# A change to a kernel

A Trainium2 kernel in raw Bass. Each change is traced through the code before it is run; then its result is given, and at the end why.

## The inputs

From the reference program:

~~~python
kernel_name = 'mk_gnn_preln_d4_gnn_r8_08bdc2'
~~~

The reference program's inputs, by name, type and shape:

~~~text
x: float32 [12500, 128]
src: int32 [212500]
dst: int32 [212500]
edge_attr_16: float32 [212500, 16]
L0_gnn_W1: float32 [128, 128]
L0_gnn_a_src1: float32 [4, 32]
L0_gnn_a_dst1: float32 [4, 32]
L0_gnn_b1: float32 [128]
L0_gnn_W2: float32 [128, 128]
L0_gnn_a_src2: float32 [1, 128]
L0_gnn_a_dst2: float32 [1, 128]
L0_gnn_b2: float32 [128]
L1_gnn_eW1: float32 [272, 128]
L1_gnn_eb1: float32 [128]
L1_gnn_eW2: float32 [128, 128]
L1_gnn_eb2: float32 [128]
L1_gnn_nW1: float32 [256, 128]
L1_gnn_nb1: float32 [128]
L1_gnn_nW2: float32 [128, 128]
L1_gnn_nb2: float32 [128]
L2_gnn_W1: float32 [128, 128]
L2_gnn_b1: float32 [128]
L2_gnn_g1: float32 [128]
L2_gnn_be1: float32 [128]
L2_gnn_W2: float32 [128, 128]
L2_gnn_b2: float32 [128]
L2_gnn_g2: float32 [128]
L2_gnn_be2: float32 [128]
L2_gnn_Wf: float32 [128, 128]
L2_gnn_bf: float32 [128]
L3_gnn_gamma: float32 [128]
L3_gnn_beta: float32 [128]
L3_gnn_W_self: float32 [128, 128]
L3_gnn_W_neigh: float32 [128, 128]
L3_gnn_b: float32 [128]
~~~

## The kernel

This version passes the check below. Parts that the changes do not touch are left out, as marked.

~~~python
from contextlib import ExitStack
import concourse.bass as bass
from concourse import mybir
F32 = mybir.dt.float32
I32 = mybir.dt.int32
BF16 = mybir.dt.bfloat16
ALU = mybir.AluOpType
ACT = mybir.ActivationFunctionType
AX_X = mybir.AxisListType.X
P = 128
N = 12500
E = 212500
D = 128
NT = (N + P - 1) // P
NP = NT * P
WIN = NP + P
ROW = 1664
G = ROW // P
K = G * P
EP = K * P
LAST = E - (P - 1) * ROW
GRP = 7
GW = GRP * P
NG = NT // GRP
HALF = 8
EI = K // (2 * HALF)
KE = (E + P - 1) // P
BT = 32
NBT = K // BT
# ... lines 30 to 35 stand in the diff
BW = P
NB = NP // BW
RW = D + 4
RQ = 4
KT = 1764
LR = 8
NT_B = (KT + P - 1) // P
NQ = KT // RQ
RB = K // HALF
FILL, FILL_AT_ONCE = 7, 6
class Signal:
    def __init__(self, sem, at):
        self.sem, self.at = sem, at
    def after(self, n):
        return n + self.at
    def passed(self, n):
        self.at += n
def build(nc, t, out, stop=99):
    ctx = ExitStack()
    with ctx:
        ctx.enter_context(nc.allow_non_contiguous_dma(reason="columns of one element a row, all short"))
# ... lines 57 to 59 left out
        def sig(name, lead=LEAD):
            signals.append(Signal(ctx.enter_context(nc.semaphore(name)), lead))
            return signals[-1]
# ... lines 63 to 68 left out
        ald_e = dram("ald_e", (K * HEADS, P))
# ... lines 70 to 75 left out
        base_d = dram("base_d", (NT_B * P,), I32)
        part_d = dram("part_d", (P, NP))
        dst_d = dram("dst_d", (K, P), I32)
        attr_d = dram("attr_d", (EP, 16))
        whole_rows = [dram(f"whole_rows{a}", (NP + 2 * K, D)) for a in range(2)]
        eb_i_d = dram("eb_i_d", (G, P), I32)
        piece_d = dram("piece_d", (2 * K,), I32)
# ... lines 83 to 86 left out
        same_d = dram("same_d", (P, ROW))
# ... lines 88 to 90 left out
        srcT = sb("srcT", [P, K + BT], I32)
        locT = sb("locT", [P, K])
        ebi = sb("ebi", [1, K], I32)
# ... lines 94 to 102 left out
        piece_idx = sb("piece_idx", [P, 2 * G], I32)
        bcol = sb("bcol", [P, 8])
        idx = sb("idx", [P, 2 * HALF], I32)
        first_at = sb("first_at", [P, 1], I32)
        start_i = sb("start_i", [P, NT], I32)
# ... lines 108 to 110 left out
        st6 = sb("st6", [P, 5 * P])
# ... lines 112 to 117 left out
        def hslot(n):
            return hs[:, n * ROW:(n + 1) * ROW]
        def fslot(n):
            return F[:, n * ROW:(n + 1) * ROW]
        row = lambda ap: ap.rearrange("(a n) -> a n", a=1)
# ... lines 123 to 127 left out
        summed = sig("summed")
# ... lines 129 to 134 left out
        achain = sig("achain")
        loads = sig("loads")
        loads2 = sig("loads2")
        stores = sig("stores")
        pe_a = sig("pe_a")
        pe_b = sig("pe_b")
        pe_c = sig("pe_c")
        act_a = sig("act_a")
        act_b = sig("act_b")
        act_c = sig("act_c")
        dve_a = sig("dve_a")
        dve_b = sig("dve_b")
        dve_c = sig("dve_c")
        brought = sig("brought")
        pe_t, pe_z, pe_m, pe_d = (sig(n) for n in ("pe_t", "pe_z", "pe_m", "pe_d"))
        turned_in, z2_ready, h1_ready, msg_ready, slot_ready, slot_picked, counted = (
            sig(n) for n in ("turned_in", "z2_ready", "h1_ready", "msg_ready", "slot_ready", "slot_picked", "counted"))
        pe_s = sig("pe_s")
        win_in = [sig(f"win_in{a}", 0) for a in range(LR)]
        packed, turned, loc_rows, softmax_step, exped, w_turned, w_ready, ends_kept, pieces_kept, ald_in = (
            sig(n) for n in ("packed", "turned", "loc_rows", "softmax_step", "exped", "w_turned", "w_ready", "ends_kept",
# ... lines 156 to 161 stand in the diff
                                    "row"))
        tallied, totals, begun, chained = (sig(n) for n in ("tallied", "totals", "begun", "chained"))
        p_in = [sig(f"p_in{b}") for b in range(2)]
        base_found, base_out = sig("base_found"), sig("base_out")
        loc_in, wins_in, attr_in = ([sig(f"{n}{a}", 0) for a in range(3)] for n in ("loc_in", "wins_in", "attr_in"))
        hot_ready, attr_turned, attrT_in, u_made, u_out, loc_packed, edge_clear, rec_clear, lns_in, normed_in = (
            sig(n) for n in ("hot_ready", "attr_turned", "attrT_in", "u_made", "u_out", "loc_packed", "edge_clear", "rec_clear",
                             "lns_in", "normed_in"))
        order_in = sig("order_in")
        index_in = [sig(f"index_in{n}") for n in range(2)]
        fetched = [[sig(f"fetched{n}_{m}") for m in range(4)] for n in range(2)]
        weights_in, rows_read, starts_ready, sent_back, tile_heads, ends_in_rows, own_counts = (
            sig(n) for n in ("weights_in", "rows_read", "starts_ready", "sent_back", "tile_heads", "ends_in_rows", "own_counts"))
        ex_zero, dve_p, act_c2 = (sig(n) for n in ("ex_zero", "dve_p", "act_c2"))
        spread = sig("spread", 0)
        picked = sig("picked", 0)
        half_in = [sig(f"half_in{b}", 0) for b in range(2)]
        half_out = [sig(f"half_out{b}") for b in range(2)]
        more_in = [sig(f"more_in{b}") for b in range(4)]
        def linker(eng, s=chain):
            def link(ins):
# ... lines 183 to 192 left out
        dstI, srcI = hslot(0).bitcast(I32), hslot(1).bitcast(I32)
        dstF, srcF, locF = hslot(2), hslot(3), hslot(4)
        same = hslot(6)
        used = [7 * ROW]
# ... lines 197 to 200 left out
        tally_h, tally_x, tile_idx = in_slot7(NT), in_slot7(NT), in_slot7(NT).bitcast(I32)
        heads_T, beyond = in_slot7(P).bitcast(I32), in_slot7(2)
# ... lines 203 to 206 left out
        ends_flat, piece_no, piece_to, piece_i = small(0), small(1), small(2), small(3).bitcast(I32)
# ... lines 208 to 212 left out
        rows = wk[:, 28 * P:28 * P + 2 * GRP * P].bitcast(I32)
        first_f = st6[:, P:P + G]
        first_i, lo_i, lo_f, hi_f = (st6[:, P + 16 * n:P + 16 * n + G] for n in range(1, 5))
# ... lines 216 to 218 left out
        with nc.Block() as block:
            @block.gpsimd
            def _(pool):
                nc.gpsimd.iota(st6[:, 0:P].bitcast(I32), pattern=[[1, P]], base=0, channel_multiplier=0).then_inc(brought.sem, 1)
                nc.gpsimd.iota(sm[:, 0:NT].bitcast(I32), pattern=[[P, NT]], base=0, channel_multiplier=1).then_inc(brought.sem, 1)
                nc.gpsimd.iota(piece_i, pattern=[[1, 2 * G]], base=0, channel_multiplier=2 * G).then_inc(brought.sem, 1)
            @block.sync
            def _(sp):
                sp.wait_ge(dve_b.sem, dve_b.after(4))
                srcf, dstf = t["src"], t["dst"]
                def in_rows(buf, ap, done):
                    for p0, p1 in ((0, 112), (112, 127)):
                        sp.dma_start(buf[p0:p1, :], ap[p0 * ROW:p1 * ROW].rearrange("(p j) -> p j", j=ROW)).then_inc(done.sem, 16)
                    sp.dma_start(buf[127:128, 0:LAST], flat(ap[127 * ROW:E])).then_inc(done.sem, 16)
                in_rows(dstI, dstf, loads)
                sp.dma_start(prevI[1:P, :], dstf[0:127 * ROW].rearrange("(p j) -> p j", j=ROW)[:, ROW - 1:ROW]).then_inc(loads.sem, 16)
                sp.dma_start(idx[0:P - 1, 1:2], dstf[LAST:E].rearrange("(p j) -> p j", j=ROW)[:, ROW - LAST:ROW - LAST + 1]).then_inc(loads.sem, 16)
# ... lines 236 to 240 left out
                sp.dma_start(xs[0:N - (NT - 1) * P, (NT - 1) * D:NT * D], t["x"][(NT - 1) * P:N, :]).then_inc(x_in.sem, 16)
                sp.wait_ge(loads.sem, loads.after(16 * 6))
            @block.scalar
            def _(act):
                act.wait_ge(dve_b.sem, dve_b.after(5))
                act.dma_start(first_W, t["L0_gnn_W1"]).then_inc(weights_in.sem, 16)
                for n, name in enumerate(("L0_gnn_a_src1", "L0_gnn_a_dst1")):
# ... lines 248 to 251 left out
            def _(v):
                link = linker(v)
                v.memset(dstI[96:128, LAST:], N).then_inc(dve_b.sem, 1)
                v.memset(srcI[96:128, LAST:], N).then_inc(dve_b.sem, 1)
# ... lines 256 to 259 left out
                link(v.tensor_copy(iota_row[:, :], st6[:, 0:P].bitcast(I32)))
                link(v.tensor_copy(sm[:, NT:2 * NT], sm[:, 0:NT].bitcast(I32)))
                link(v.tensor_copy(pcol[:, :], sm[:, NT:NT + 1]))
                v.tensor_scalar(bounds, iota_row[:, 0:NB], float(BW), BW - 0.5, ALU.mult, ALU.add)
                v.memset(below[:, 0:1], float(-ROW))
# ... lines 265 to 269 left out
                v.memset(F[:, 0:4 * ROW], 0.0)
# ... lines 271 to 274 left out
                link(v.tensor_copy(first_i.bitcast(I32), first_f))
                link(v.tensor_scalar(lo_i.bitcast(I32), first_i.bitcast(I32), P - 1, None, ALU.bitwise_and))
                link(v.tensor_copy(lo_f, lo_i.bitcast(I32)))
# ... lines 278 to 311 left out
        def row_stats(v, src, q):
            for j in range(GRP):
                c = q * GRP + j
                v.bn_stats(st6[:, bass.ds(c * 6, 6)], src[:, bass.ds(c * D, D)]).then_inc(dve_s.sem, 1)
        def stats_of(v, src, q):
            for j in range(GRP):
                c = q * GRP + j
                v.bn_stats(st6[:, c * 6:c * 6 + 6], src[:, c * D:(c + 1) * D]).then_inc(dve_s.sem, 1)
        def mean_and_rstd(v, act_done, stats_here=True):
            st = st6[:, 0:NT * 6].rearrange("p (i s) -> p i s", s=6)
            col = lambda n: st[:, :, n:n + 1].rearrange("p i s -> p (i s)")
# ... lines 323 to 326 left out
            v.tensor_tensor(a, col(1), col(4), ALU.add)
            v.tensor_tensor(b, col(1), col(4), ALU.subtract)
            link(v.tensor_tensor(rstd[:, :], col(2), col(5), ALU.add))
# ... lines 330 to 339 left out
        def norm_on_act(act, src, dst, q, func, done):
            for c in range(q * GRP, (q + 1) * GRP):
                last = act.activation(dst[:, c * D:(c + 1) * D], src[:, c * D:(c + 1) * D], func,
                                      scale=rstd[:, c:c + 1], bias=nmr[:, c:c + 1])
            last.then_inc(done.sem, 1)
        def layer_norm(src, dst, have_stats=False, next_stats=False, loading=()):
            on_dve = [] if next_stats else [q for q in range(NG) if q % 2]
            with nc.Block() as block:
# ... lines 348 to 354 left out
                def _(v):
                    if not have_stats:
                        with v.Fori(0, NG) as i:
                            row_stats(v, src, i)
                    mean_and_rstd(v, act_a)
                    for n, q in enumerate(on_dve):
                        sg, dg = (group(a[:, q * GW:(q + 1) * GW]) for a in (src, dst))
# ... lines 362 to 365 left out
                    if next_stats:
                        for q in range(NG):
                            v.wait_ge(act_c.sem, act_c.after(q + 1))
                            for j in range(GRP):
                                c = q * GRP + j
                                last = v.bn_stats(st6[:, c * 6:c * 6 + 6], dst[:, c * D:(c + 1) * D])
                                last.then_inc(dve_s.sem, 1)
                @block.scalar
                def _(act):
# ... lines 375 to 377 left out
                    for q in range(NG):
                        if q not in on_dve:
                            norm_on_act(act, src, dst, q, ACT.Relu, act_c)
# ... lines 381 to 392 left out
        def rows_of(table, q):
            at_q = slice(q * GW, (q + 1) * GW) if isinstance(q, int) else bass.ds(q * GW, GW)
            return table[at_q, 0:D].rearrange("(i p) f -> p i f", p=P)
        def project(weight, table, from_f=False, bias=None, scale=False, init_f=False, al=None, heads=0,
# ... lines 397 to 403 left out
            with nc.Block() as block:
# ... lines 405 to 448 left out
                if al is not None:
                    @block.gpsimd
                    def _(pool):
                        for i in range(NT):
                            n = min(P, N + 1 - i * P)
                            if i % GRP == 0:
                                pool.wait_ge(dve_b.sem, dve_b.after(i // GRP + 1))
                            pool.indirect_dma_start(ex, bass.IndirectOffsetOnAxis(start_i[0:n, i:i + 1], 0),
# ... lines 457 to 508 left out
                def _(sp):
# ... lines 510 to 515 left out
                    for q in range(NG):
# ... lines 517 to 519 left out
                        if al is not None:
                            sp.dma_start(table[q * GW:(q + 1) * GW, :].rearrange("(i p) f -> p i f", p=P), in_rows(q % 2))\
                                .then_inc(half_out[q % 2].sem, 16)
                        else:
                            sp.dma_start(rows_of(table, q), group(ost[q % 2])).then_inc(half_out[q % 2].sem, 16)
# ... lines 525 to 549 left out
        QUAD = 4
# ... lines 551 to 558 left out
        def first_nodes(k0):
            return nc.values_load_multi_w_load_instructions(
                ebi[0:1, k0:k0 + HALF], engines=[mybir.EngineType.DVE], min_val=0, max_val=NP,
                skip_runtime_bounds_check_because="dst holds node numbers")[1]
# ... lines 563 to 566 left out
        index_lists = [ald[0:QUAD, n * P:(n + 1) * P].bitcast(I32) for n in range(2)]
        single_rows = [st6[:, 0:QUAD * P], wk[:, 34 * P:38 * P]]
        def fetch_rows(eng, engine, table, quads, n, between=None):
            for m, g in enumerate(quads):
                if m > 0:
                    eng.wait_ge(summed.sem, summed.after(quads[m - 1] + 1))
                eng.dma_start(index_lists[n], t["src"][g * QUAD * P:(g + 1) * QUAD * P].rearrange("(u e) -> u e", e=P))\
                    .then_inc(index_in[n].sem, 16)
                eng.wait_ge(index_in[n].sem, index_in[n].after(16 * (m + 1)))
                for u in range(QUAD):
                    for e0 in range(0, P, HALF):
                        at_row = nc.values_load_multi_w_load_instructions(
                            index_lists[n][u:u + 1, e0:e0 + HALF], engines=[engine], min_val=0, max_val=N,
                            skip_runtime_bounds_check_because="src holds node numbers")[1]
                        for e in range(HALF):
                            eng.dma_start(single_rows[n][e0 + e:e0 + e + 1, u * P:(u + 1) * P], table[bass.ds(at_row[e], 1), 0:D])\
# ... lines 583 to 585 left out
        def aggregate(table, loading=(), pe_beside=None, dve_beside=None, act_program=None, last_load=None):
            NH, NQD, NBK, W4 = K // HALF, K // QUAD, 6, QUAD * P
            tiles_of = lambda g: min(QUAD, KE - g * QUAD)
            singles = [BY_SP, () if act_program is not None else BY_ACT]
            gathers_in = lambda g: 0 if any(g in quads for quads in singles) else tiles_of(g)
            gathered_upto = lambda g: 16 * sum(gathers_in(h) for h in range(g % 4, g + 1, 4))
            zeros = wk[0:1, 4 * HALF * P:4 * HALF * P + W4 // 2].bitcast(BF16)
            with nc.Block() as block:
                @block.sync
                def _(sp):
                    for dst, src in loading:
                        sp.dma_start(dst, src).then_inc(loads.sem, 16)
                    fetch_rows(sp, mybir.EngineType.SP, table, singles[0], 0, last_load)
# ... lines 599 to 601 left out
                def _(pool):
                    for g in range(NQD):
                        if g % 2 == 0 and g >= 4:
                            pool.wait_ge(summed.sem, summed.after(g - 2))
                        for u in range(gathers_in(g)):
                            k = g * QUAD + u
                            pool.indirect_dma_start(gbuf[g % 4 * QUAD + u], None, table, bass.IndirectOffsetOnAxis(srcT[:, edges_of(k)], 0))\
                                .then_inc(gathered[g % 4].sem, 16)
                @block.tensor
                def _(pe):
                    for g in range(NQD):
                        if g % 2 == 0:
                            ahead = nc.values_load_multi_w_load_instructions(
                                ebi[0:1, g * QUAD:(g + 2) * QUAD], engines=[mybir.EngineType.PE], min_val=0, max_val=3 * P,
                                skip_runtime_bounds_check_because="dst holds every node in order")[1]
# ... lines 617 to 624 left out
                        for n, quads in enumerate(singles):
                            if g in quads:
                                m = quads.index(g)
# ... lines 628 to 631 left out
                        for u in range(tiles_of(g)):
                            j = (g * QUAD + u) % (2 * HALF)
                            at = g % NBK * W4
                            to = PS[:, at:at + P] if u == 0 else PS[:, bass.ds(ahead[g % 2 * QUAD + u] + at, P)]
                            last = pe.matmul(to, rows[u], onehot[j], start=False, stop=u == tiles_of(g) - 1, skip_group_check=True)
                        last.then_inc(summed.sem, 1)
# ... lines 638 to 641 left out
                else:
                    @block.scalar
                    def _(act):
                        fetch_rows(act, mybir.EngineType.Activation, table, singles[1], 1)
                @block.vector
                def _(v):
                    def make(h):
                        if h >= 2:
                            v.wait_ge(summed.sem, summed.after(2 * h - 2))
# ... lines 651 to 656 left out
                    for g in range(NQD):
                        if g % 8 == 0:
                            starts = nc.values_load_multi_w_load_instructions(
                                ebi[0:1, g * QUAD:(g + 8) * QUAD:QUAD], engines=[mybir.EngineType.DVE], min_val=0, max_val=NP,
                                skip_runtime_bounds_check_because="dst holds node numbers")[1]
                        cols = F[:, bass.ds(starts[g % 8], W4)]
                        v.wait_ge(summed.sem, summed.after(g + 1))
# ... lines 664 to 670 left out
            for a, s in enumerate(gathered[0:4]):
                s.passed(16 * sum(gathers_in(g) for g in range(a, NQD, 4)))
            for n, quads in enumerate(singles):
                index_in[n].passed(16 * len(quads))
                for m in range(len(quads)):
                    fetched[n][m].passed(16 * QUAD * P)
            summed.passed(NQD)
# ... lines 678 to 680 left out
        def attention(heads, table, ald_table, ex, whole_rows, next_columns=None, fills=None, sums_from=None):
            R = heads * BT
            TW = D + heads
            HALF_ROW = ROW // 2
            held = [F[:, h * ROW:(h + 1) * ROW] for h in range(heads)]
            same = F[:, ROW * HEADS:ROW * (HEADS + 1)]
            raw = [F[:, ROW * (HEADS + 1):ROW * (HEADS + 1) + HALF_ROW * heads], wk[:, P:P + HALF_ROW * heads]]
            alh = wk[:, 0:heads]
            gt = [hs[:, s * BT * TW:(s + 1) * BT * TW].rearrange("p (j f) -> p j f", f=TW) for s in range(2)]
# ... lines 690 to 695 left out
            pack_al, pack_loc, loc_r, ald_r, z, t1, p_r, w_r, same_r = (in_wk(P) for _ in range(9))
            md, cut_r, w_c, ends = in_wk(2 * P), in_wk(P + 1), in_wk(P), in_wk(NBT * 4)
            m_r, d_r = md[:, 0:P], md[:, P:2 * P]
            heads_of = lambda a: a[:, 0:R].rearrange("p (h j) -> p h j", j=BT)
            w_psum = lambda s: bank(6 + s, P)
            def gather(pool, n, j):
                pool.indirect_dma_start(gt[n % 2][:, j, :], None, table,
                                        bass.IndirectOffsetOnAxis(srcT[:, n * BT + j:n * BT + j + 1], 0)).then_inc(half_in[n % 2].sem, 16)
            with nc.Block() as block:
                @block.gpsimd
                def _(pool):
                    pool.indirect_dma_start(alh, None, ald_table,
                                            bass.IndirectOffsetOnAxis(first_at[:, 0:1], 0)).then_inc(picked.sem, 16)
                    for j in range(BT):
                        gather(pool, 0, j)
                @block.scalar
                def _(act):
                    for m in range(2):
                        act.dma_start(raw[m], ex.rearrange("(p m j) h -> m p (j h)", p=P, m=2)[m]).then_inc(ald_in.sem, 16)
                @block.sync
                def _(sp):
                    sp.dma_start(same, same_d).then_inc(loads2.sem, 16)
                    rows = ald_e[0:K * heads, :].rearrange("(g u h j) c -> u h j g c", u=P // BT, h=heads, j=BT)
                    for h in range(heads):
                        sp.wait_ge(dve_a.sem, dve_a.after(h + 1))
                        for u in range(P // BT):
                            sp.dma_start(rows[u, h], held[h][u * BT:(u + 1) * BT, :].rearrange("j (g c) -> j g c", c=P))\
                                .then_inc(stores.sem, 16)
                    sp.wait_ge(stores.sem, stores.after(16 * heads * (P // BT)))
                @block.vector
                def _(v):
                    v.wait_ge(loads2.sem, loads2.after(16))
                    v.wait_ge(picked.sem, picked.after(16))
                    v.wait_ge(ald_in.sem, ald_in.after(32))
# ... lines 730 to 734 left out
                            ins = v.tensor_tensor_scan(held[h][:, at], same[:, at], ad, start, ALU.mult, ALU.add)
                            if m == 0:
                                ins.then_inc(dve_b.sem, 1)
                                v.wait_ge(dve_b.sem, dve_b.after(h + 1))
                            else:
                                ins.then_inc(dve_a.sem, 1)
            loads2.passed(16)
            picked.passed(16)
            ald_in.passed(32)
            dve_a.passed(heads)
            dve_b.passed(heads)
            stores.passed(16 * heads * (P // BT))
            MASKS, SUMMED_AL, LOGITS, MAX, SHIFTED, SUM, WEIGHTS, STEPS = 2, 3, 4, 6, 7, 9, 11, 11
            QH = BT // HALF
            QB = BT // QUAD
            RING = 3
            NATTR = 50
            ATTR = E // NATTR
            FILLS = KT // (FILL * FILL_AT_ONCE)
            ZW = 396
# ... lines 755 to 763 stand in the diff
                            act.wait_ge(turned.sem, turned.after(n * 2))
                        act.copy(heads_of(pack_loc), locT[:, n * BT:(n + 1) * BT].unsqueeze(1).broadcast_to([P, heads, BT]))\
                            .then_inc(packed.sem, 1)
                        act.wait_ge(turned.sem, turned.after(n * 2 + 1))
                        if n > 0:
                            act.wait_ge(softmax_step.sem, softmax_step.after((n - 1) * STEPS + MASKS))
                        act.copy(loc_r[0:R, :], bank(4, P)[0:R, :]).then_inc(loc_rows.sem, 1)
# ... lines 771 to 776 stand in the diff
                                 md[0:R, :].rearrange("p (w c) -> p w c", c=P)[:, :, 0:P:P - 1]).then_inc(ends_kept.sem, 1)
                        for g in range(n * QB, (n + 1) * QB):
                            act.wait_ge(summed.sem, summed.after(g + 1))
                            act.copy(kept.rearrange("p (e k) -> p k e", e=2)[:, g * QUAD:(g + 1) * QUAD, :],
                                     in_bank(g).rearrange("p (j c) -> p j c", c=P)[:, :, 0:P:P - 1]).then_inc(pieces_kept.sem, 1)
                @block.gpsimd
                def _(pool):
                    for n in range(1, NBT):
                        for h in range(QH):
# ... lines 786 to 798 stand in the diff
                                         t["edge_attr_16"][rows, :].rearrange("(a b) d -> a (b d)", a=10)).then_inc(loads.sem, 16)
                        if fills is not None and n == 0:
                            sp.wait_ge(dve_a.sem, dve_a.after(1))
                            sp.dma_start(fills[0][0:WIN, :].rearrange("(p i) d -> p (i d)", p=P).rearrange("p (m c) -> p m c", c=ZW),
                                         blank.unsqueeze(1).broadcast_to([P, 32, ZW])).then_inc(late_zero.sem, 16)
                        if fills is not None and 1 <= n <= FILLS:
# ... lines 805 to 810 stand in the diff
                    if heads > 1:
                        sp.wait_ge(loads.sem, loads.after(16 * NATTR))
                @block.tensor
                def _(pe):
                    for n in range(NBT):
                        s = n % 2
                        pe.wait_ge(packed.sem, packed.after(2 * n + 1))
                        if n > 0:
                            pe.wait_ge(loc_rows.sem, loc_rows.after(n))
                        pe.transpose(bank(4, P)[0:R, :], pack_loc[:, 0:R], ident[:, :]).then_inc(turned.sem, 1)
                        pe.wait_ge(packed.sem, packed.after(2 * n + 2))
                        if n > 0:
                            pe.wait_ge(softmax_step.sem, softmax_step.after((n - 1) * STEPS + SUMMED_AL))
                        pe.transpose(bank(5, P)[0:R, :], pack_al[:, 0:R], ident[:, :]).then_inc(turned.sem, 1)
                        pe.wait_ge(softmax_step.sem, softmax_step.after(n * STEPS + WEIGHTS))
                        if n > 0:
                            pe.wait_ge(scaled.sem, scaled.after(n * QH - 1))
                        pe.transpose(w_psum(s), w_r, ident[:, :]).then_inc(w_turned.sem, 1)
                        for g in range(n * QB, (n + 1) * QB):
                            if g >= RING:
                                pe.wait_ge(added.sem, added.after((g - RING + 1) * QUAD))
# ... lines 832 to 835 left out
                            for u in range(QUAD):
                                j = g % QB * QUAD + u
                                last = pe.matmul(tile_of(in_bank(g), u), gt[s][:, j, 0:D], onehot[j % (2 * HALF)], start=True, stop=True)
                            last.then_inc(summed.sem, 1)
                @block.vector
                def _(v):
                    v.memset(same_r[0:R, 0:1], 0.0)
# ... lines 843 to 847 left out
                    v.memset(cut_r[0:R, 0:1], -BIG)
                    v.memset(cut_r[0:R, P:P + 1], -BIG)
# ... lines 850 to 854 left out
                    for n in range(NBT):
                        s = n % 2
                        def onehots(h):
                            q = n * QH + h
                            if q >= 2:
                                v.wait_ge(summed.sem, summed.after(2 * q - 2))
# ... lines 861 to 864 left out
                        def scale(h):
                            g4 = gt[s][:, h * HALF:(h + 1) * HALF, 0:D].rearrange("p j (h d) -> p j h d", h=heads)
                            w4 = w_psum(s)[:, 0:R].rearrange("p (h j) -> p j h", j=BT)[:, h * HALF:(h + 1) * HALF, :]
                            v.tensor_tensor(g4, g4, w4.unsqueeze(3).broadcast_to([P, HALF, heads, D // heads]), ALU.mult)\
                                .then_inc(scaled.sem, 1)
                        def add(h):
                            k0 = n * BT + h * HALF
                            first_dst = first_nodes(k0)
                            for j in range(HALF):
                                k = k0 + j
                                cols = F[:, bass.ds(first_dst[j] + 1, P - 2)]
# ... lines 876 to 882 left out
                        def step(ins):
                            steps[0] += 1
                            ins.then_inc(softmax_step.sem, 1)
                            v.wait_ge(softmax_step.sem, softmax_step.after(n * STEPS + steps[0]))
                        v.wait_ge(loc_rows.sem, loc_rows.after(n + 1))
                        step(v.tensor_tensor(same_r[0:R, 1:], loc_r[0:R, 1:], loc_r[0:R, :-1], ALU.is_equal))
                        step(v.tensor_scalar(cut_r[0:R, 1:P], same_r[0:R, 1:], -1.0, BIG, ALU.add, ALU.mult))
                        onehots(0)
                        v.wait_ge(turned.sem, turned.after(2 * n + 2))
                        v.wait_ge(ald_in.sem, ald_in.after((n + 1) * 16))
                        step(v.tensor_tensor(z[0:R, :], bank(5, P)[0:R, :], ald_r[0:R, :], ALU.add))
                        step(v.scalar_tensor_tensor(z[0:R, :], z[0:R, :], SLOPE, z[0:R, :], ALU.mult, ALU.max))
                        step(v.tensor_tensor_scan(t1[0:R, :], cut_r[0:R, 0:P], z[0:R, :], -BIG, ALU.add, ALU.max))
                        if n > 0:
                            v.wait_ge(ends_kept.sem, ends_kept.after(n))
                        step(v.tensor_tensor_scan(m_r[0:R, ::-1], cut_r[0:R, 1:][:, ::-1], t1[0:R, ::-1], -BIG, ALU.add, ALU.max))
                        step(v.tensor_tensor(p_r[0:R, :], z[0:R, :], m_r[0:R, :], ALU.subtract))
                        onehots(1)
                        v.wait_ge(exped.sem, exped.after(n + 1))
                        step(v.tensor_tensor_scan(t1[0:R, :], same_r[0:R, :], p_r[0:R, :], 0.0, ALU.mult, ALU.add))
                        step(v.tensor_tensor_scan(d_r[0:R, ::-1], cut_r[0:R, 1:][:, ::-1], t1[0:R, ::-1], -BIG, ALU.add, ALU.max))
                        step(v.reciprocal(t1[0:R, :], d_r[0:R, :]))
                        if n > 0:
                            v.wait_ge(w_turned.sem, w_turned.after(n))
                        step(v.tensor_tensor(w_r[0:R, :], p_r[0:R, :], t1[0:R, :], ALU.mult))
                        v.wait_ge(w_turned.sem, w_turned.after(n + 1))
                        scale(0)
                        scale(1)
                        for h in range(2, QH):
                            add(h - 2)
                            onehots(h)
# ... lines 914 to 919 stand in the diff
            for one in (loc_rows, exped, ends_kept, w_turned):
                one.passed(NBT)
            summed.passed(NBT * QB)
            pieces_kept.passed(NBT * QB)
            ald_in.passed(16 * NBT)
            if heads > 1:
                loads.passed(16 * NATTR)
            if fills is not None:
                dve_a.passed(1)
                late_zero.passed(16 * (1 + FILLS))
            onehot_ready.passed(NBT * QH)
            scaled.passed(NBT * QH)
            added.passed(K)
            for b, one in enumerate(half_in):
                one.passed(16 * sum(min(BT, KE - n * BT) for n in range(b, NBT, 2)))
            WD = 2 * G
            used = [0]
            sq = in_wk(heads * NBT)
            pieces, runs, sums = in_wk(heads * WD), in_wk(heads * WD), in_wk(heads * WD)
            t1, cut, cut_next, carry, crow = (in_wk(w) for w in (WD, WD, WD, 4 * HEADS, 3 * P))
            crow = crow[0:HEADS, :]
            zh = [pieces[:, h * WD:(h + 1) * WD] for h in range(heads)]
            runh = [runs[:, h * WD:(h + 1) * WD] for h in range(heads)]
            in_tiles = lambda a: a.rearrange("p (h g e) -> p h g e", g=G, e=2)
            alone = same_ends[:, :].rearrange("p (g e) -> p g e", e=2)[:, :, 1]
            spread_c = in_wk(2 * K)
            coef = spread_c.rearrange("p (g e c) -> p g e c", e=2, c=P)
            run = spread_c
            weighed, keep_b = hs[:, 0:2 * K], hs[:, 2 * K:4 * K]
            piece_rows = weighed.rearrange("p (m f) -> p m f", f=D)
            whole = [hs[:, 2 * K + b * GW:2 * K + (b + 1) * GW] for b in range(2)]
            with nc.Block() as block:
                def ends_in(eng, u0):
                    for u in range(u0, P // BT, 2):
                        for h in range(heads):
                            eng.dma_start(sq[u * BT:(u + 1) * BT, h * NBT:(h + 1) * NBT].rearrange("j (g w) -> j g w", w=4),
                                          ends[h * BT:(h + 1) * BT, :].rearrange("j (g u w) -> j g u w", u=P // BT, w=4)[:, :, u])\
                                .then_inc(loads.sem, 16)
                @block.sync
                def _(sp):
                    ends_in(sp, 0)
                    sp.dma_start(keep_b, row(keep_d).broadcast_to([P, 2 * K])).then_inc(loads2.sem, 16)
                    sp.wait_ge(loads.sem, loads.after(16 * heads * (P // BT)))
                @block.scalar
                def _(act):
                    ends_in(act, 1)
                    if next_columns is not None:
                        for dst, src in next_columns[0]:
                            act.dma_start(dst, src).then_inc(more_in[0].sem, 16)
                @block.vector
                def _(v):
# ... lines 971 to 974 left out
                    v.wait_ge(loads.sem, loads.after(16 * heads * (P // BT)))
                    for h in range(heads):
                        of_w = sq[:, h * NBT:(h + 1) * NBT].rearrange("p (g w e) -> p g w e", w=2, e=2)
# ... lines 978 to 981 left out
            loads.passed(16 * heads * (P // BT))
# ... lines 983 to 1004 left out
            def segment_total(kind):
                hold, op0, op1, none = {"max": (cut, ALU.add, ALU.max, -BIG), "sum": (same_ends[:, :], ALU.mult, ALU.add, 0.0)}[kind]
# ... lines 1007 to 1058 left out
            segment_total("sum")
            with nc.Block() as block:
# ... lines 1061 to 1106 left out
                def _(pool):
                    for n in range(2 * G):
                        pool.wait_ge(dve_c.sem, dve_c.after(2 * G + n + 1))
                        pool.indirect_dma_start(whole_rows, bass.IndirectOffsetOnAxis(piece_idx[:, n:n + 1], 0),
# ... lines 1111 to 1157 left out
        with nc.Block() as block:
            @block.gpsimd
            def _(pool):
                for c in range(NT):
                    if c % GRP == 0 and c >= 2 * GRP:
                        pool.wait_ge(rows_read.sem, rows_read.after(c // GRP - 1))
                    pool.indirect_dma_start(rows[:, c % (2 * GRP) * P:(c % (2 * GRP) + 1) * P], None, dst_d,
                                            bass.IndirectOffsetOnAxis(tile_idx[:, c:c + 1], 0)).then_inc(half_in[c // GRP % 2].sem, 16)
                pool.wait_ge(starts_ready.sem, starts_ready.after(1))
                pool.wait_ge(ex_zero.sem, ex_zero.after(32))
                for i in range(NT):
                    n = min(P, N + 1 - i * P)
                    if i % GRP == 0:
                        pool.wait_ge(dve_b.sem, dve_b.after(i // GRP + 1))
                    pool.indirect_dma_start(ex4, bass.IndirectOffsetOnAxis(start_i[0:n, i:i + 1], 0),
# ... lines 1173 to 1211 left out
            def _(act):
                act.dma_start(ex4.rearrange("(p j) h -> p (j h)", p=P), F[:, 0:ROW * HEADS]).then_inc(ex_zero.sem, 16)
                act.dma_start(ex1.rearrange("(p j) h -> p (j h)", p=P), F[:, 0:ROW]).then_inc(ex_zero.sem, 16)
                act.dma_start(attr_d[E:EP, :].rearrange("(a b) d -> a (b d)", a=4), F[0:4, 0:(EP - E) * 4]).then_inc(tables_zero.sem, 16)
# ... lines 1216 to 1247 left out
            def _(v):
                link = linker(v)
                def gathered_rows(q):
                    v.wait_ge(half_in[q % 2].sem, half_in[q % 2].after((q // 2 + 1) * (16 * GRP)))
# ... lines 1252 to 1255 left out
                def stats(c0, c1):
                    for c in range(c0, c1):
                        v.bn_stats(st6[:, c * 6:c * 6 + 6], xs[:, c * D:(c + 1) * D]).then_inc(dve_s.sem, 1)
# ... lines 1259 to 1285 left out
                st = st6[:, 0:NT * 6].rearrange("p (i s) -> p i s", s=6)
                col = lambda n: st[:, :, n:n + 1].rearrange("p i s -> p (i s)")
                sum_m, gap = sm[:, 0:NT], sm[:, 2 * NT:3 * NT]
                v.tensor_tensor(sum_m, col(1), col(4), ALU.add)
                v.tensor_tensor(gap, col(1), col(4), ALU.subtract)
                link(v.tensor_tensor(rstd[:, :], col(2), col(5), ALU.add))
# ... lines 1292 to 1311 left out
                v.tensor_tensor(link_next[:, :], dstF[:, ROW - 1:ROW], beyond[:, 1:2], ALU.is_equal)
# ... lines 1313 to 1354 left out
                for n, b in enumerate(own):
# ... lines 1356 to 1361 left out
                v.tensor_scalar(below[:, 1 + ON_ACT:], below[:, 1 + ON_ACT:], 2.0, -float(ROW), ALU.mult, ALU.add)
# ... lines 1363 to 1408 left out
        for s in half_in:
# ... lines 1410 to 1440 left out
        slot_i = [from_wk_end(HALF, I32) for _ in range(RING3)]
# ... lines 1442 to 1448 left out
        full_i = in_hs(NB, I32)
        pm8, p_i = in_hs(1), in_hs(2, I32)
# ... lines 1451 to 1478 left out
        loc_i, spare, base_f, base_i = in_F(P, I32), in_F(NB), in_F(NT_B), in_F(NT_B, I32)
# ... lines 1480 to 1484 left out
        rows_used = lambda n: min(HALF, (E - n * HALF // P * P + ROW - 1) // ROW - n * HALF % P)
        sent = lambda n: 16 * sum(rows_used(m) for m in range(n % RING3, n, RING3))
# ... lines 1487 to 1495 left out
        with nc.Block() as block:
            @block.sync
            def _(sp):
# ... lines 1499 to 1507 left out
                def first_rows(n):
                    return nc.values_load_multi_w_load_instructions(
                        ebi[0:1, n * HALF:(n + 1) * HALF], engines=[mybir.EngineType.SP], min_val=0, max_val=NP,
                        skip_runtime_bounds_check_because="dst holds node numbers")[1]
                def bring_windows(n, first=None):
                    r = n % RING3
                    first = first_rows(n) if first is None else first
                    for j in range(HALF):
                        sp.dma_start(tile_of(b_win[r], j), tab_b[bass.ds(first[j], P), :]).then_inc(wins_in[r].sem, 16)
                for q in range(SHARED):
                    bring_shared(q)
                for dst, src in ((W[0], t["L1_gnn_eW1"][0:D, :]), (W[1], t["L1_gnn_eW1"][D:2 * D, :]), (W[2], t["L1_gnn_eW2"]),
                                 (W[3], t["L1_gnn_nW1"][0:D, :]), (bcol[:, 0:1], colv(t["L1_gnn_nb1"])),
                                 (eb1, row(t["L1_gnn_eb1"]).broadcast_to([P, D])),
                                 (bias_b[0], row(t["L1_gnn_nb2"]).broadcast_to([P, D])),
                                 (bias_b[1], row(t["L1_gnn_eb2"]).broadcast_to([P, D])), (locT[:, :], loc_d)):
                    sp.dma_start(dst, src).then_inc(loads.sem, 16)
# ... lines 1525 to 1626 left out
            def _(v):
# ... lines 1628 to 1649 left out
                def select(n, h):
# ... lines 1651 to 1655 left out
                    v.tensor_reduce(slot_f[:, h * QUAD:(h + 1) * QUAD], chosen[h].rearrange("p (j c) -> p j c", c=NB), AX_X, ALU.add)\
                        .then_inc(packed.sem, 1)
                def number(n):
# ... lines 1659 to 1661 left out
                    v.wait_ge(packed.sem, packed.after(2 * n + 2))
# ... lines 1663 to 1718 left out
                st = st6[:, 0:NT * 6].rearrange("p (i s) -> p i s", s=6)
                col = lambda n: st[:, :, n:n + 1].rearrange("p i s -> p (i s)")
                sum_m, gap = sm[:, 0:NT], sm[:, 2 * NT:3 * NT]
                v.wait_ge(dve_s.sem, dve_s.after(NT))
                v.tensor_tensor(sum_m, col(1), col(4), ALU.add)
                v.tensor_tensor(gap, col(1), col(4), ALU.subtract)
                link(v.tensor_tensor(rstd[:, :], col(2), col(5), ALU.add))
# ... lines 1726 to 1866 left out
            def _(pool):
# ... lines 1868 to 1870 left out
                for n in range(RB):
# ... lines 1872 to 1876 left out
                    for j in range(rows_used(n)):
                        pool.indirect_dma_start(rec_d, bass.IndirectOffsetOnAxis(slot_i[r][:, j:j + 1], 0),
# ... lines 1879 to 1887 left out
        for s in (pe_z, pe_m, slot_picked, packed, u_made, u_out, loc_packed):
# ... lines 1889 to 1912 left out
        bases = wk[0:1, 6 * RQ * P:6 * RQ * P + KT].bitcast(I32)
        in_rows = lambda s: u_rows[s].rearrange("e (u w) -> e u w", w=RW)
        starts = ebi[0:1, :].rearrange("a (g u) -> a g u", u=QUAD)
        at_base = lambda n, eng: nc.values_load_multi_w_load_instructions(
            bases[0:1, bass.ds(n * RQ, RQ)], engines=[eng], min_val=0, max_val=NP - P,
            skip_runtime_bounds_check_because="the table holds first nodes of buckets")[1]
        with nc.Block() as block:
            @block.sync
            def _(sp):
# ... lines 1922 to 1931 left out
                def windows_in(n, s):
                    first = at_base(n, mybir.EngineType.SP)
                    for u in range(RQ):
                        sp.dma_start(tile_of(a_win[s], u), tab[bass.ds(first[u], P), :]).then_inc(win_in[s].sem, 16)
# ... lines 1936 to 1961 left out
            def _(v):
                def step(n, s, h):
# ... lines 1964 to 1969 left out
                    if inside(n, -FAR):
# ... lines 1971 to 1974 left out
                        first = at_base(n - FAR, mybir.EngineType.DVE)
                        v.wait_ge(pe_s.sem, pe_s.after(n - FAR + 1))
                        for u in range(RQ):
                            cols = F[:, bass.ds(first[u], BW)]
# ... lines 1979 to 2102 left out
        def batch_norm(weight=None):
            half = GW // 2
            tail = N - (2 * NG - 1) * half
# ... lines 2106 to 2156 left out
        with nc.Block() as block:
# ... lines 2158 to 2169 left out
            def _(v):
# ... lines 2171 to 2174 left out
                for n, q in enumerate(on_dve):
# ... lines 2176 to 2181 left out
            def _(sp):
                for q in range(NG):
                    if q in on_dve:
                        sp.wait_ge(dve_c.sem, dve_c.after(on_dve.index(q) + 1))
# ... lines 2186 to 2199 left out
        def turn_own_rows(pe, g):
            c = own_step(g, 8)
            if c is not None:
                pe.wait_ge(dve_c.sem, dve_c.after(c))
                for u, i in enumerate(tiles_in(c)):
# ... lines 2205 to 2214 left out
        def bring_dinv(sp):
            sp.wait_ge(dve_c.sem, dve_c.after(NCH))
            sp.dma_start(dinv_b, row(dinv_d).broadcast_to([P, NP])).then_inc(more_in[0].sem, 16)
            sp.wait_ge(more_in[0].sem, more_in[0].after(16))
        columns = lambda n: [(bcol[:, m:m + 1], colv(t["L2_gnn_" + name + n])) for m, name in enumerate(("b", "g", "be"))]
# ... lines 2220 to 2232 left out
        aggregate(tab, loading=columns("2") + [(W[0], t["L2_gnn_Wf"]), (bias_b[0], row(t["L2_gnn_bf"]).broadcast_to([P, D]))],
# ... lines 2234 to 2264 left out
        with nc.Block() as block:
# ... lines 2266 to 2277 left out
            def _(v):
                mean_and_rstd(v, act_a)
                for q in range(NG):
                    v.wait_ge(act_c.sem, act_c.after(q + 1))
                    for j in range(GRP):
                        c = q * GRP + j
                        v.bn_stats(st6[:, c * 6:c * 6 + 6], hs[:, c * D:(c + 1) * D]).then_inc(dve_c.sem, 1)
        dve_s.passed(NT); dve_b.passed(2); dve_c.passed(NT); act_a.passed(1); act_c.passed(NG)
        with nc.Block() as block:
# ... lines 2287 to 2296 left out
            def _(v):
                mean_and_rstd(v, act_a, stats_here=False)
                for n, q in enumerate(on_dve):
# ... lines 2300 to 2305 left out
            def _(sp):
                for q in range(NG):
                    if q in on_dve:
                        sp.wait_ge(dve_c.sem, dve_c.after(on_dve.index(q) + 1))
# ... lines 2310 to 2323 left out
        def own_rows_pe(pe, g):
# ... lines 2325 to 2330 left out
            if c is not None:
                pe.wait_ge(dve_a.sem, dve_a.after(NG + c))
                for u, i in enumerate(tiles_in(c)):
# ... lines 2334 to 2336 left out
            if c is not None:
                pe.wait_ge(dve_b.sem, dve_b.after(3))
                pe.wait_ge(act_a.sem, act_a.after(c + 1))
                for u, i in enumerate(tiles_in(c)):
# ... lines 2341 to 2367 left out
        aggregate(tab, loading=[(W[0], t["L3_gnn_W_self"]), (W[1], t["L3_gnn_W_neigh"]),
                                (bias_b[0], row(t["L3_gnn_b"]).broadcast_to([P, D])),
# ... lines 2370 to 2373 left out
        with nc.Block() as block:
# ... lines 2375 to 2392 left out
            def _(sp):
# ... lines 2394 to 2400 left out
                sp.dma_start(out[(NT - 1) * P:N, :], xs[0:N - (NT - 1) * P, (NT - 1) * P:]).then_inc(stores.sem, 16)
                sp.wait_ge(stores.sem, stores.after(16 * (NG + 1)))
_FIELDS = ["x", "src", "dst", "edge_attr_16",
# ... lines 2404 to 2408 left out
def kernel(**inputs):
# ... lines 2410 to 2418 left out
    out = nc.dram_tensor("out_0_dram", (N, D), F32, kind="ExternalOutput").ap()
# ... lines 2420 to 2422 left out
~~~

## The check

Each version is built for the chip and then run in the instruction-level simulator with its race detector on. The run must end, and the outputs must be finite and agree with the reference within bounds. A version can fail by a data race, a semaphore race, a deadlock, NaN or inf, wrong values, a read of memory that it has not written, or a refusal by the build. The simulator fills memory that was never written with NaN and refuses most reads of bytes that still belong to an earlier tile.

## Change 1, to the kernel above

~~~diff
--- before.py
+++ after.py
@@ -30,6 +30,7 @@
 HEADS = 4
 HID = 32
 SLOPE = 0.2
+ROWS_AT_ONCE = 32
 BIG = 1e30
 EPS = 1e-5
 LEAD = 64
@@ -156,6 +157,7 @@
                              "pieces_kept", "ald_in"))
         scattered = [sig(f"scattered{a}", 0) for a in range(4)]
         idx_taken = sig("idx_taken")
+        tile_in = [sig(f"tile_in{b}", 0) for b in range(2)]
         row_in = [sig(f"row_in{a}", 0) for a in range(LR)]
         p_z, p_max, p_add, p_exp, p_stats, p_root, p_norm_a, p_norm_d, p_turned, p_copied, p_product, p_row = (
             sig(f"p_{n}") for n in ("z", "max", "add", "exp", "stats", "root", "norm_a", "norm_d", "turned", "copied", "product",
@@ -755,9 +757,17 @@
             empty, blank = wk[:, 6 * GW - FILL * RW:], wk[:, 6 * GW - FILL * RW - ZW:6 * GW - FILL * RW]
             iota_g = PS[:, 3 * 512:3 * 512 + P]
             in_bank = lambda g: bank(g % RING)
+            first_edge = lambda col: col % P * ROW + col // P * P
+            BY_ROWS = [n for n in range(3, NBT - 2, 2) if first_edge(n * BT + BT - 1) + P <= E]
+            by_rows = lambda n, j: n in BY_ROWS and j == BT - 1
+            row_list = st6[0:1, 0:P].bitcast(I32)
+            own_tile = st6[:, P:P + TW]
             with nc.Block() as block:
                 @block.scalar
                 def _(act):
+                    def bring_ald(n):
+                        act.dma_start(ald_r[0:R, :], ald_e[n * R:(n + 1) * R, :]).then_inc(ald_in.sem, 16)
+                    bring_ald(0)
                     for n in range(NBT):
                         s = n % 2
                         if n > 0:
@@ -771,6 +781,8 @@
                         act.wait_ge(half_in[s].sem, half_in[s].after(n // 2 * (16 * BT) + 16 * min(BT, KE - n * BT)))
                         act.copy(heads_of(pack_al), gt[s][:, :, D:].rearrange("p j h -> p h j")).then_inc(packed.sem, 1)
                         act.wait_ge(softmax_step.sem, softmax_step.after(n * STEPS + SHIFTED))
+                        if n + 1 < NBT:
+                            bring_ald(n + 1)
                         act.activation(p_r[0:R, :], p_r[0:R, :], ACT.Exp).then_inc(exped.sem, 1)
                         act.wait_ge(softmax_step.sem, softmax_step.after(n * STEPS + SUM))
                         act.copy(ends[0:R, n * 4:n * 4 + 4].rearrange("p (w e) -> p w e", e=2),
@@ -786,13 +798,26 @@
                             if n >= 2:
                                 pool.wait_ge(summed.sem, summed.after((n - 2) * QB + 2 * h + 2))
                             for j in range(h * HALF, min((h + 1) * HALF, KE - n * BT)):
-                                gather(pool, n, j)
+                                if not by_rows(n, j):
+                                    gather(pool, n, j)
                 @block.sync
                 def _(sp):
+                    def fetch_tile(n):
+                        m = BY_ROWS.index(n)
+                        edges = first_edge(n * BT + BT - 1)
+                        sp.wait_ge(packed.sem, packed.after(2 * (n - 2) + 2))
+                        sp.dma_start(row_list, row(t["src"][edges:edges + P])).then_inc(index_in[0].sem, 16)
+                        sp.wait_ge(index_in[0].sem, index_in[0].after(16 * (m + 1)))
+                        for e0 in range(0, P, ROWS_AT_ONCE):
+                            at_row = nc.values_load_multi_w_load_instructions(
+                                row_list[:, e0:e0 + ROWS_AT_ONCE], engines=[mybir.EngineType.SP], min_val=0, max_val=N,
+                                skip_runtime_bounds_check_because="src holds node numbers")[1]
+                            for e in range(ROWS_AT_ONCE):
+                                sp.dma_start(own_tile[e0 + e:e0 + e + 1, :], table[bass.ds(at_row[e], 1), :]).then_inc(tile_in[m % 2].sem, 16)
+                        sp.wait_ge(tile_in[m % 2].sem, tile_in[m % 2].after(16 * P * (m // 2 + 1)))
+                        sp.wait_ge(summed.sem, summed.after((n - 1) * QB))
+                        sp.dma_start(gt[n % 2][:, BT - 1, :], own_tile).then_inc(half_in[n % 2].sem, 16)
                     for n in range(NBT):
-                        if n > 0:
-                            sp.wait_ge(softmax_step.sem, softmax_step.after((n - 1) * STEPS + SUMMED_AL))
-                        sp.dma_start(ald_r[0:R, :], ald_e[n * R:(n + 1) * R, :]).then_inc(ald_in.sem, 16)
                         if heads > 1 and n < NATTR:
                             rows = slice(n * ATTR, (n + 1) * ATTR)
                             sp.dma_start(attr_d[rows, :].rearrange("(a b) d -> a (b d)", a=10),
@@ -805,6 +830,8 @@
                             some = slice((n - 1) * FILL_AT_ONCE, n * FILL_AT_ONCE)
                             sp.dma_start(fills[1].rearrange("(p m j) w -> p m (j w)", p=P, j=FILL)[:, some],
                                          empty.unsqueeze(1).broadcast_to([P, FILL_AT_ONCE, FILL * RW])).then_inc(late_zero.sem, 16)
+                        if n in BY_ROWS:
+                            fetch_tile(n)
                     if fills is not None:
                         sp.wait_ge(late_zero.sem, late_zero.after(16 * (1 + FILLS)))
                     sp.wait_ge(ald_in.sem, ald_in.after(16 * NBT))
@@ -914,6 +941,9 @@
                             scale(h)
                         add(QH - 2)
                         add(QH - 1)
+            index_in[0].passed(16 * len(BY_ROWS))
+            for b, one in enumerate(tile_in):
+                one.passed(16 * P * len(BY_ROWS[b::2]))
             packed.passed(2 * NBT)
             turned.passed(2 * NBT)
             softmax_step.passed(STEPS * NBT)
~~~

### Trace

1. Hunks in order.
   - `ROWS_AT_ONCE = 32`: register loads per batch.
   - `tile_in`: two new semaphores, lead 0.
   - New names in attention: `first_edge`, `BY_ROWS`, `by_rows`, `row_list = st6[0:1, 0:P]`, `own_tile = st6[:, P:P+TW]`. On the scalar queue, `bring_ald(0)`.
   - Scalar queue: `bring_ald(n + 1)` after SHIFTED of block n.
   - Pool: skips `by_rows` tiles. Sync: new `fetch_tile`; its `ald_r` load and the SUMMED_AL wait are gone.
   - Sync: `fetch_tile(n)` closes the trip.
   - `passed` for `index_in[0]` and `tile_in`.

2. Constants. K = 1664, NBT = 52, BT = 32, QB = 8, QH = 4, STEPS = 11. `range(3, 50, 2)` gives odd n from 3 to 49. For n = 3, the column is 127 and `first_edge` is 127*1664 = 211328; plus 128 is 211456, within 212500. For n = 35, the column is 1151: 211328 + 1024 + 128 = 212480, admitted. For n = 39 it is 212608, excluded; 43 and 47 fall too. `BY_ROWS` is 3..37 odd (18 values) plus 41, 45, 49, which makes 21. All use slot 1.

3. Does `first_edge` name the edges that `srcT[:, col]` names? `ald_e` is stored as `(g u h j) c` from `held[h][u * BT:(u + 1) * BT]` viewed `j (g c)`. Block n is therefore g*4+u, and tile j is row u*32+j of a [128, 1664] edge layout. Column col holds edges (col%128)*1664 + (col//128)*128 onward, which is `first_edge`. `rows_used` uses the same division. The fill of `srcT` is left out, but weights and rows must pair up under this order.
   The gather bound `KE - n*BT` at n = 51 stops at 29 tiles, which under this order leaves out columns 1661 to 1663. That bound is unchanged and no by-rows tile lies there, so the new path does not alter what it does.

4. Moved `ald_r` load. Trip 0: `bring_ald(0)` is issued at the block's start; `ald_e` was fully stored in the previous block, where sync ends with `sp.wait_ge(stores.sem, ...)`. DVE waits `ald_in.after((n + 1) * 16)` = 16. DVE reads `ald_r` in step 3. Counting the steps: compare 1, cut 2, add 3, leaky 4, scans 5 and 6, subtract 7. The scalar engine waits for step 7 of block n before the overwrite, so the reader has finished. Only one load is in flight, since step 7 of n follows DVE's wait for load n. On the last trip `n + 1 < NBT` stops it; the total is 52, matching `16 * NBT`. Two DMAs cannot fill each other's count.

5. The removed sync wait also paced the attr and fill DMAs. Does anything else rest on it? The attr copies are DRAM to DRAM, from an input into separate rows. Fill source `blank` is covered by `dve_a.after(1)` at n = 0. `empty` adjoins it; its memset is in left-out lines, and formerly softmax step 3 of block 0 also stood before its first read. If one memset covers both, or the increment is on the last of them, the `dve_a` wait on the same queue suffices. The printed lines do not show it; this stays a residual risk. With heads 1 and `fills` None nothing of this runs.

6. `fetch_tile`, first trip, n = 3, m = 0. It waits for `packed.after(4)`, i.e. block 1 packed. It loads 128 indices and waits for `index_in[0]` at 16. Four batches of 32 registers issue 128 row DMAs on `tile_in[0]`, and the wait is 16*128*1 = 2048, the sum of all of them. So no partial count can satisfy it. Then it waits for `summed.after(16)`: all eight groups of blocks 0 and 1 are done, so the matmuls no longer read gt[1]. The pool's own wait for tile 31 was (n-2)*8 + 2*3 + 2 = 16 as well. The scalar copy from gt[1] of block 1 is covered by `packed`, and the DVE scaling precedes the matmul.

7. Middle trip, n = 5, m = 1. Can the new rows overwrite `own_tile` while the DMA to gt of n = 3 still reads it? The DMA rules give these two no order on one queue. The wait is `packed.after(2*3+2)` = 8, the second packing of block 3, which waited on `half_in[1]` with all 32 shares, this DMA's 16 included. That completion closes it. `row_list` is likewise free: its registers were consumed before the `tile_in` wait passed. Each destination row was fully waited before the copy.

8. `half_in[1]` count. Pool adds 31*16 and sync 16, 512 as before. Could pool increments of block 5 stand in for sync's missing one of block 3? Pool for n = 5, h = 0 waits for `summed` 3*8+2 = 26, which needs block 3's matmuls, hence its weights, hence its packing, hence the full 512. No substitution. `half_in.passed` remains right.

9. Cycle check. Sync at n waits only for block n-2's packing and summing. Where block n-2 is in `BY_ROWS`, it needs its own tile, sent on sync's earlier trip. The `ald_r` loads no longer sit on sync, so block n-1 is not held by it: its softmax takes `ald_r` from the scalar queue. The scalar engine in block n waits for `half_in`, after `pieces_kept` of n-1, and sync needs neither. No cycle. The last fetch is n = 49, m = 20: `tile_in[0]` wait 2048*11 = 22528; `passed` counts are 11 and 10 entries, agreeing.

10. Second call (the one-head layer). `tile_in[0]` would reach 45056. The Trainium skill does not give the largest semaphore value. `index_in[0]` starts from its passed count.

11. Bytes and shapes. `own_tile` ends at column 128+132 = 260 of 640. `row_list` is columns 0..127 of partition 0, disjoint. The table row is TW wide, the width the gather into `gt[..][:, j, :]` takes. Indices are at most N, as in the gather. Other `st6` users shown are the setup values, the `bn_stats` and `single_rows` in `aggregate`, all in other blocks. The left-out attention lines could use `st6`, and none printed does.

12. Builder limits. 32 values live on SP against at most 8 elsewhere. The Trainium skill does not state a register count, so no refusal can be shown. The DMA operands are SBUF and DRAM, fp32 to fp32 (int32 to int32 for `row_list`), no cast, legal on SP. Each row DMA has few descriptors.

13. Weighing. No fault is established. The riskiest new access is the reuse of `own_tile` with the copy into gt; it is closed by `sp.wait_ge(packed.sem, packed.after(2 * (n - 2) + 2))` together with the `summed` wait. What stays open is the 32-register batch, hidden `st6` use and the hidden memset of `empty`. The forecast is a pass.

Verdict before the run: it passes the check (chance of passing: 79 in 100).

### Result

The version failed with a semaphore race.

~~~text
SemaphoreRace: SP (I-9888) increments semaphore 236:half_in1 from 1792 to 1808 and is not ordered after Pool (I-4300)'s wait for it >= 1792, which can be met by Pool (I-4147) (incremented it to 1312), Pool (I-4150) (incremented it to 1328), Pool (I-4153) (incremented it to 1344), Pool (I-4156) (incremented it to 1360), Pool (I-4159) (incremented it to 1376), Pool (I-4162) (incremented it to 1392), Pool (I-4165) (incremented it to 1408), Pool (I-4168) (incremented it to 1424), Pool (I-4172) (incremented it to 1440), Pool (I-4175) (incremented it to 1456), Pool (I-4178) (incremented it to 1472), Pool (I-4181) (incremented it to 1488), Pool (I-4184) (incremented it to 1504), Pool (I-4187) (incremented it to 1520), Pool (I-4190) (incremented it to 1536), Pool (I-4193) (incremented it to 1552), Pool (I-4197) (incremented it to 1568), Pool (I-4200) (incremented it to 1584), Pool (I-4203) (incr
~~~

## Trying a fix

SP increments `half_in1` from 1792 to 1808 without order after Pool's wait (I-4300) for 1792. The table reads leave 49*16 = 784; block 1 makes 1296; block 3's 31 gathers reach 1792, and SP's copy is the remaining 16. The list of Pool increments is cut. No printed attention line makes Pool wait on `half_in`; likely the wait belongs to descriptor-ring reuse during block 4 and covers the last gather of block 3. Change 1's `sp.dma_start(gt[n % 2][:, BT - 1, :], own_tile).then_inc(half_in[n % 2].sem, 16)` adds a second queue to that count. A repair must leave `half_in` to Pool and give the copy its own counted wait. `index_in[1]`, idle in attention, supplies it without a new semaphore. The gathers in `aggregate` already count apart from fetched rows.

~~~diff
--- before.py
+++ after.py
@@ -779,5 +779,7 @@
                             act.wait_ge(softmax_step.sem, softmax_step.after((n - 1) * STEPS + MASKS))
                         act.copy(loc_r[0:R, :], bank(4, P)[0:R, :]).then_inc(loc_rows.sem, 1)
-                        act.wait_ge(half_in[s].sem, half_in[s].after(n // 2 * (16 * BT) + 16 * min(BT, KE - n * BT)))
+                        act.wait_ge(half_in[s].sem, half_in[s].after(16 * sum(min(BT, KE - m * BT) - (m in BY_ROWS) for m in range(s, n + 1, 2))))
+                        if n in BY_ROWS:
+                            act.wait_ge(index_in[1].sem, index_in[1].after(16 * (BY_ROWS.index(n) + 1)))
                         act.copy(heads_of(pack_al), gt[s][:, :, D:].rearrange("p j h -> p h j")).then_inc(packed.sem, 1)
                         act.wait_ge(softmax_step.sem, softmax_step.after(n * STEPS + SHIFTED))
@@ -817,5 +819,5 @@
                         sp.wait_ge(tile_in[m % 2].sem, tile_in[m % 2].after(16 * P * (m // 2 + 1)))
                         sp.wait_ge(summed.sem, summed.after((n - 1) * QB))
-                        sp.dma_start(gt[n % 2][:, BT - 1, :], own_tile).then_inc(half_in[n % 2].sem, 16)
+                        sp.dma_start(gt[n % 2][:, BT - 1, :], own_tile).then_inc(index_in[1].sem, 16)
                     for n in range(NBT):
                         if heads > 1 and n < NATTR:
@@ -942,5 +944,6 @@
                         add(QH - 2)
                         add(QH - 1)
-            index_in[0].passed(16 * len(BY_ROWS))
+            for one in index_in:
+                one.passed(16 * len(BY_ROWS))
             for b, one in enumerate(tile_in):
                 one.passed(16 * P * len(BY_ROWS[b::2]))
@@ -962,5 +965,5 @@
             added.passed(K)
             for b, one in enumerate(half_in):
-                one.passed(16 * sum(min(BT, KE - n * BT) for n in range(b, NBT, 2)))
+                one.passed(16 * sum(min(BT, KE - n * BT) - (n in BY_ROWS) for n in range(b, NBT, 2)))
             WD = 2 * G
             used = [0]
~~~

Only Pool gathers now raise `half_in`, so SP can neither meet nor follow its wait unordered. The scalar engine needs both counts before packing. SP sends its next copy only after `packed` of the preceding odd block, hence after that wait. Both `passed` totals drop or add 16 for each of the 21 tiles. Risks are a hidden wait with the old total, hidden use of `index_in[1]`, and the large `tile_in` counts in the second call; a pass is more likely. Chance of passing: 82 in 100.

The patched version passed the check.

The run confirms that counting SP's copy apart from `half_in` closes the race, on the simulator only, not on a chip. It cures the fault and keeps the by-rows fetch. The ring as the wait's origin was a guess that the run does not test, and `index_in[1]` being idle in attention rested partly on left-out lines.

## Why change 1 failed

An increment that a wait for at least a count did not count, and that could replace one that it did, escapes this report only when ordered after the wait, or after the increments that it counted; this rule is settled from the checking tools. Before the change, Pool alone raised `half_in` in attention, in its own program order around its wait. SP's early increment could replace one gather's share. Whether a chip would be harmed depends on what the Pool wait guards, which is not printed.

The trace in hindsight. Step 8 went wrong. It asked whether "pool increments of block 5 stand in for sync's missing one of block 3" and closed with "No substitution". That tests one direction and one waiter, the scalar wait for the full 512. It never asked whether sync's 16 could stand in for one of Pool's 31.

The print showed enough for suspicion: `gather` and the new copy increment one semaphore from two queues, and SP's guards are `packed` of block n-2, `index_in[0]`, `tile_in` and `summed` up to block n-2. None orders SP after block n's 31 gathers. That a wait for the count of Pool's gathers alone exists is shown only by the message. Step 13 named the reuse of `own_tile` as the riskiest access, but the shared semaphore was riskier. The patched version leaves that reuse and the `ald_r` order of step 4 as they were, and passes.

To carry over. When one of several Pool gathers is moved to another queue's DMA, give that DMA its own semaphore. A full-sum wait in the consumer does not cover a wait for the count of Pool's gathers alone, including one that the kernel text does not write.
